# A change to a kernel

A Trainium2 kernel in Tile. Each change is traced through the code before it is run; then its result is given, and at the end why.

## The inputs

From the reference program:

~~~python
kernel_name = 'mk_conv_attn_hybrid_d4_conv_nchw96_1eb0de'
~~~

The reference program's inputs, by name, type and shape:

~~~text
x: float32 [4, 96, 64, 64]
L0_conv_in_norm_g: float32 [96]
L0_conv_in_norm_b: float32 [96]
L0_conv_in_proj_w: float32 [384, 96]
L0_conv_conv_w: float32 [192, 1, 3, 3]
L0_conv_conv_b: float32 [192]
L0_conv_x_proj_w: float32 [4, 38, 192]
L0_conv_dt_w: float32 [4, 192, 6]
L0_conv_dt_b: float32 [4, 192]
L0_conv_A_logs: float32 [768, 16]
L0_conv_Ds: float32 [768]
L0_conv_out_norm_g: float32 [192]
L0_conv_out_norm_b: float32 [192]
L0_conv_out_proj_w: float32 [96, 192]
L1_conv_weight: float32 [96, 96, 3, 3]
L1_conv_bias: float32 [96]
L1_conv_offset_w: float32 [18, 96, 3, 3]
L1_conv_offset_b: float32 [18]
L1_conv_mask_w: float32 [9, 96, 3, 3]
L1_conv_mask_b: float32 [9]
L2_attn_w1: float32 [192, 96]
L2_attn_bn1_gamma: float32 [192]
L2_attn_bn1_beta: float32 [192]
L2_attn_bn1_mean: float32 [192]
L2_attn_bn1_var: float32 [192]
L2_attn_r: float32 [192, 192]
L2_attn_i: float32 [192, 192]
L2_attn_rb: float32 [192]
L2_attn_ib: float32 [192]
L2_attn_w2: float32 [96, 192]
L2_attn_bn2_gamma: float32 [96]
L2_attn_bn2_beta: float32 [96]
L2_attn_bn2_mean: float32 [96]
L2_attn_bn2_var: float32 [96]
L2_ffn_W1: float32 [384, 96]
L2_ffn_b1: float32 [384]
L2_ffn_W2: float32 [96, 384]
L2_ffn_b2: float32 [96]
L3_attn_Wqkv: float32 [96, 288]
L3_attn_bqkv: float32 [288]
L3_attn_Wff: float32 [96, 96]
L3_attn_bff: float32 [96]
L3_ffn_W1: float32 [384, 96]
L3_ffn_b1: float32 [384]
L3_ffn_W2: float32 [96, 384]
L3_ffn_b2: float32 [96]
~~~

## The kernel

This version passes the check below. Parts that the changes do not touch are left out, as marked.

~~~python
from contextlib import ExitStack
import numpy as np
import concourse.bass as bass
import concourse.tile as tile
from concourse import mybir
F32 = mybir.dt.float32
F16 = mybir.dt.float16
BF16 = mybir.dt.bfloat16
F8 = mybir.dt.float8e5
I32 = mybir.dt.int32
U32 = mybir.dt.uint32
AF = mybir.ActivationFunctionType
ALU = mybir.AluOpType
PSUM = bass.MemoryType.PSUM
# ... lines 15 to 19 left out
T = 1024
NT = L // T
CH = 512
NCH = L // CH
# ... lines 24 to 33 left out
def prepare(x, **w):
# ... lines 35 to 130 left out
    head = np.arange(96) // 16
# ... lines 132 to 158 stand in the diff
        self.ends[engine] = max(self.ends[engine], ready) + us
        return self.ends[engine]
    def queue(self, step, ready):
        end = ready
# ... lines 163 to 165 left out
        ends = [end]
        for engine in (DVE, POOL):
            if step.work[engine]:
                ends.append(self.add(engine, step.work[engine], end))
# ... lines 170 to 225 stand in the diff
            self.over = True
            return False
        self.piped = step is None or step is BLOCKED
        if isinstance(step, Step):
            self.ready = net.clock.queue(step, net.clock.now())
        return step is not BLOCKED
class Net:
    def __init__(self, ctx, tc, ins):
# ... lines 234 to 236 left out
        self.dram = ctx.enter_context(tc.tile_pool(name="scratch", bufs=1, space=DRAM))
        self.psum = ctx.enter_context(tc.tile_pool(name="mm", bufs=3, space=PSUM))
# ... lines 239 to 248 left out
        self.minus_one = self.const.tile([128, 1], F32, name="minus_one")
# ... lines 250 to 256 stand in the diff
        self.nc.sync.dma_start(t, src)
        return t
# ... lines 259 to 269 stand in the diff
        last = {}
        why = mybir.DependencyInfo(mybir.DependencyClass.NoSync, mybir.DependencyReason.DATA)
        for ins in list(self.nc.cur_bb.bb.instructions):
            if not ins.is_executable:
                continue
            if ins.engine in last:
                self.tc.add_manual_dep(ins, last[ins.engine], why, reason="program order")
# ... lines 277 to 282 left out
        yield cost(act=1.9)
# ... lines 284 to 286 left out
        yield cost(dve=2.2)
# ... lines 288 to 292 left out
        st = pool.tile([C, NCH, 6], F32, name=f"gnst{key}", tag="gnst")
# ... lines 294 to 299 left out
        yield cost(dve=0.4)
# ... lines 301 to 303 left out
        yield cost(pe=0.3)
# ... lines 305 to 310 left out
        yield cost(dve=1.6)
# ... lines 312 to 314 left out
        yield cost(pe=0.3)
# ... lines 316 to 318 left out
    def centred(self, x, cen, dst, key, pool, bias=None):
# ... lines 320 to 322 left out
        def chain(j):
            cs = slice(j * CH, (j + 1) * CH)
            pc = self.mm(f"lnc{key}_{j}", C)
            nc.tensor.matmul(pc, lhsT=cen, rhs=x[:, cs], start=True, stop=True)
            sq = pool.tile([C, CH], F32, name=f"lnq{key}_{j}", tag="lnq", bufs=2)
            d, view = dst(j)
            if bias is None:
                nc.scalar.activation(sq, pc, AF.Square)
                nc.scalar.copy(d, view(pc))
            else:
                nc.scalar.activation(sq, pc, AF.Square, bias=bias)
                nc.scalar.activation(d, view(pc), AF.Identity, bias=bias)
            yield cost(pe=0.7, act=1.2)
            nc.tensor.matmul(
                var, lhsT=self.selv96[:C, j, :], rhs=sq, start=(j == 0), stop=(j == NCH - 1)
            )
            yield cost(pe=0.7)
        yield from pipe(self, (chain(j) for j in range(NCH)), 2)
# ... lines 341 to 353 left out
    def __init__(self, b, k, step, g, i, q):
        self.b, self.k, self.step, self.g, self.i = b, k, step, g, i
        self.s = i + 4 * q
        self.back = k >= 2
        self.j = NT - 1 - step if self.back else step
        self.n = 8 * g + self.s
        self.key = f"{b}_{k}_{self.j}_{g}_{self.s}"
        self.first_of_block = i == 0 and q == 0
        self.first_of_step = self.first_of_block and g == 0
        self.ts = slice(self.j * T, (self.j + 1) * T)
    def along(self, t):
        return t[:, ::-1] if self.back else t
class Layer0:
    def __init__(self, ctx, net, x1):
        self.net, self.x1 = net, x1
# ... lines 369 to 381 left out
        with tc.tile_pool(name="l0prep", bufs=1) as tp:
# ... lines 383 to 389 left out
        self.u_d = [dram.tile([DI, L], F32, name=f"u{b}") for b in range(B)]
        self.z_d = [dram.tile([DI, L], F32, name=f"z{b}") for b in range(B)]
        self.de_d = [dram.tile([KG, DI, L], F32, name=f"de{b}") for b in range(B)]
        self.du_d = [dram.tile([KG, 3, DI, L], BF16, name=f"du{b}") for b in range(B)]
# ... lines 394 to 400 stand in the diff
        net = self.net
        tc, nc, ins = net.tc, net.nc, net.ins
        with tc.tile_pool(name=f"l0u{b}", bufs=1) as up:
            us = []
            yield from self.inputs(b, up, us)
            with tc.tile_pool(name=f"l0b{b}", bufs=1) as sm:
# ... lines 407 to 411 left out
                yield wait(4.0)
                xdbl = {}
                def chains():
                    yield self.projected(b, 0, us, xp_a, xp_c, sm, xdbl)
                    for j in range(NCH):
                        for ks in ((1,), (0, 1), (3,), (2, 3), (0,), (2,)):
# ... lines 418 to 424 stand in the diff
        xc = up.tile([128, L], F32, name=f"xc{b}", tag="xc")
        us += [xa, xa.rearrange("p (h w) -> p w h", w=W), xc]
# ... lines 427 to 432 left out
        with tc.tile_pool(name=f"l0a{b}", bufs=1) as big:
# ... lines 434 to 436 left out
    def normed_rows(self, b, x, pad, rows, as_rows):
        net = self.net
        tc, nc = net.tc, net.nc
        with tc.tile_pool(name=f"l0n{b}", bufs=2) as sm:
            for edge in (pad[:, 0, :], pad[:, PW - 1, :], pad[:, :, 0], pad[:, :, PW - 1]):
                nc.gpsimd.memset(edge, 0.0)
            yield wait(4.0)
# ... lines 444 to 458 left out
            def chain(j):
                pb = net.spread(rs, j, C, f"0_{b}")
                yield cost(pe=0.9, holds=1)
                r = rows(pad, j)
                nc.vector.tensor_mul(r, r, as_rows(pb))
                yield cost(dve=0.7)
                nc.scalar.activation(r, r, AF.Identity, scale=net.vec(V_ING, C), bias=net.vec(V_INB, C))
                yield cost(act=0.8)
            yield from pipe(self.net, (chain(j) for j in range(NCH)), 3)
    def convolved(self, b, pad, xa, xc, rows, as_rows):
        net = self.net
        tc, nc, ins = net.tc, net.nc, net.ins
        with tc.tile_pool(name=f"l0i{b}", bufs=1) as sm:
# ... lines 472 to 475 left out
            yield wait(4.0)
            xct_v = xc.rearrange("p (w h) -> p h w", h=H)
            def chain(j):
                cs = slice(j * CH, (j + 1) * CH)
                r0 = j * NR
                for g in range(2):
# ... lines 482 to 495 left out
                    else:
                        nc.scalar.activation(xc[:64, cs], pp[:64], AF.Silu, bias=net.vec(V_CBC, 64))
                        nc.scalar.activation(
                            xct_v[64:, r0 : r0 + NR, :],
                            as_rows(pp[64:]),
                            AF.Silu,
# ... lines 502 to 508 stand in the diff
                    nc.tensor.matmul(pz, lhsT=wz[:, c0 : c0 + n], rhs=rows(pad, j), start=True, stop=True)
                    zt = sm.tile([128, CH], F32, name=f"zt{g}_{b}_{j}", tag=f"zt{g}")
# ... lines 511 to 514 left out
                for c0, n, zt in zts:
# ... lines 516 to 523 stand in the diff
        cs = slice(j * CH, (j + 1) * CH)
# ... lines 525 to 538 left out
    def steps(self, b, ks, j, us, dtw, sm, xdbl):
        net = self.net
        nc = net.nc
        cs = slice(j * CH, (j + 1) * CH)
        tk = f"{b}_{j}_" + "".join(str(k) for k in ks)
# ... lines 544 to 549 stand in the diff
            o, m = (pd[64 * q : 64 * q + 64], slice(128, DI)) if both else (pd, slice(0, 128))
            rows = slice(64, 64 + R + 1) if h else slice(2 * NS, 2 * NS + R + 1)
            nc.tensor.matmul(o, lhsT=dtw[rows, q, m], rhs=xdbl[q, j][rows], start=True, stop=True)
        ex = tile_of("ex", 3)
        nc.scalar.activation(ex, pd, AF.Abs)
        nc.scalar.activation(ex, ex, AF.Exp, scale=-1.0)
        lw, w1 = tile_of("lw", 1), tile_of("w1", 1)
# ... lines 557 to 569 stand in the diff
                rl.rearrange("p (w h) -> p w h", h=H),
                us[1][:, j * NR : (j + 1) * NR, :],
            )
        else:
            nc.gpsimd.tensor_mul(ex, rl, us[2 if both else 0][:, cs])
# ... lines 575 to 581 stand in the diff
        nc.gpsimd.tensor_sub(ex, ex, du[:, 0, :])
        yield cost(pool=1.3)
# ... lines 584 to 595 stand in the diff
# ... lines 596 to 604 left out
# ... lines 605 to 611 stand in the diff
                    (u.b, u.k, both, 2 * u.j + h) in self.ready for both in (False, True) for h in range(2)
# ... lines 613 to 615 left out
            if n == 0:
                while loaded < ahead:
                    self.fetch(units[loaded], units[loaded - 1] if loaded else None)
# ... lines 619 to 639 stand in the diff
        b, k, j, g, ts = u.b, u.k, u.j, u.g, u.ts
        c0 = 64 * g
        halves = [slice(j * T + h * CH, j * T + (h + 1) * CH) for h in range(2)]
        if u.first_of_step:
            u.bc = sp.tile([128, 2, T], F32, name=f"bc{u.key}", tag="bc")
# ... lines 645 to 648 left out
                u.state = sp.tile([128, DI // D8], F32, name=f"st{u.key}", tag="st")
# ... lines 650 to 653 left out
        if u.first_of_block:
            u.du = []
            for q in range(2):
# ... lines 657 to 671 stand in the diff
        nc.scalar.dma_start(u.da, src.unsqueeze(0).to_broadcast([NS, D8, T]))
    def decay(self, u):
        u.decayed = self.net.clock.add(ACT, 1.15, 0.0)
        a = u.k * (DI // D8) + u.n
        self.net.nc.scalar.activation(u.da, u.da, AF.Exp, scale=self.al[:, a : a + 1])
# ... lines 677 to 688 left out
    def recur(self, u):
        nc, clock = self.net.nc, self.net.clock
# ... lines 691 to 697 stand in the diff
        )
    def keep(self, u):
        if u.step < NT - 1:
            self.net.clock.add(ACT, 0.2, self.scanned[1])
            last = 0 if u.back else T - 1
# ... lines 703 to 729 stand in the diff
        u.sums["yb"] = self.sp.tile([128, CH], F32, name=f"yb{u.key}", tag="yb", bufs=1)
        self.net.clock.add(ACT, 0.6, 0.0)
        self.net.nc.scalar.copy(u.sums["yb"], u.sums["py"])
    def store(self, u):
        yb = u.sums["yb"]
        c0 = 64 * u.g
        for h in range(2):
            hs = slice(u.j * T + h * CH, u.j * T + (h + 1) * CH)
            self.net.nc.sync.dma_start(self.y_d[u.b][u.k][c0 : c0 + 64, hs], yb[64 * h : 64 * h + 64])
        if u.back and u.g == NG - 1:
            self.summed.add((u.b, u.k, u.j))
    def behind(self, b):
        net = self.net
        tc, nc, ins = net.tc, net.nc, net.ins
        HB = 2
        while not all((b, 3, j) in self.summed for j in range(NT)):
# ... lines 746 to 749 left out
        ):
            cen_a, cen_c, wo_a, wo_c = (net.load(q, big) for q in ("cen_a", "cen_c", "wo_a", "wo_c"))
            for j0 in range(NCH - HB, -1, -HB):
                if j0 % (NCH // 2) == NCH // 2 - HB:
# ... lines 754 to 760 left out
                    yield wait(4.0)
# ... lines 762 to 768 left out
                def centred(i):
# ... lines 770 to 776 left out
                    yield wait(5.0)
# ... lines 778 to 781 left out
                    for g, (o, c0, n) in enumerate(((ca, 0, 128), (cc, 128, D2))):
# ... lines 783 to 790 left out
                        nc.tensor.matmul(
# ... lines 792 to 795 left out
# ... lines 796 to 802 stand in the diff
                net.hold(-1)
                def gated(i):
# ... lines 805 to 824 left out
                    yield cost(pool=2.6, new=True)
# ... lines 826 to 838 stand in the diff
        tc, nc = net.tc, net.nc
        self.tables = [net.dram.tile([GE, 4 * C], F32, name=f"table{q}") for q in range(2)]
        self.views = [t.rearrange("(y x) d -> y x d", x=GW) for t in self.tables]
    def cleared(self):
        tc, nc = self.net.tc, self.net.nc
        with tc.tile_pool(name="l1z", bufs=1, side="right") as zp:
# ... lines 845 to 847 left out
            for v in self.views:
                for lo in (0, GW - 2):
                    nc.sync.dma_start(v[lo : lo + 2].rearrange("y x d -> x y d"), zero)
                    yield wait(6.0)
                    nc.sync.dma_start(v[:, lo : lo + 2], zero)
                    yield wait(6.0)
    def image(self, b):
        tc = self.net.tc
        with tc.tile_pool(name=f"l1i{b}", bufs=1, side="right") as ix:
# ... lines 857 to 862 left out
        net = self.net
        tc, nc = net.tc, net.nc
        with tc.tile_pool(name=f"l1o{b}", bufs=1, side="right") as keep:
# ... lines 866 to 868 left out
    def offsets(self, b, om):
        net = self.net
        tc, nc = net.tc, net.nc
        with tc.tile_pool(name=f"l1a{b}", bufs=1, side="right") as pre:
# ... lines 873 to 878 left out
            yield wait(4.0)
# ... lines 880 to 896 left out
            def chunk(j):
                r0 = j * NR
                po = net.mm(f"po{b}_{j}", 27)
                for k in range(9):
                    dy, dx = divmod(k, 3)
                    nc.tensor.matmul(
# ... lines 903 to 906 left out
# ... lines 907 to 916 stand in the diff
                    nc.tensor.transpose(pt[:, q, :], x[:, 128 * t : 128 * t + 128], net.ident[:C, :C])
                pix = pre.tile([128, 4, C], F32, name=f"pix{b}_{j}", tag="pix", bufs=2)
                nc.scalar.copy(pix, pt)
                pm = net.mm(f"pm{b}_{j}")[:, : 4 * 27].rearrange("p (q c) -> p q c", c=27)
# ... lines 921 to 935 stand in the diff
        with tc.tile_pool(name=f"l1p{b}", bufs=1, side="right") as pre:
            base = net.load("base", pre)
            yield wait(4.0)
# ... lines 939 to 977 left out
    def sample(self, b, idx, wt):
        net = self.net
        tc, nc = net.tc, net.nc
        with tc.tile_pool(name=f"l1g{b}", bufs=1, side="right") as gp:
            wdc = gp.tile([C, 9, C], F32, name=f"wdc{b}", tag="wdc")
# ... lines 983 to 988 stand in the diff
                g = gp.tile([128, 9, 4 * C], F32, name=f"g{key}", tag="g", bufs=2)
                for k in range(9):
# ... lines 991 to 996 left out
                    yield cost(pool=1.3, wait=5.0 * (k == 8))
# ... lines 998 to 1000 left out
# ... lines 1001 to 1007 stand in the diff
                    sts[j] = gp.tile([C, 9, 256], F32, name=f"st{b}_{j}", tag="st")
                st = sts[j]
# ... lines 1010 to 1035 stand in the diff
        self.net = net
        wp = ctx.enter_context(tc.tile_pool(name="l2w", bufs=1))
        self.dft1, self.idft1 = (net.load(q, wp) for q in ("dft1", "idft1"))
        self.rbib = wp.tile([65, DI], F32, name="rbib")
        for q in range(2):
            nc.sync.dma_start(self.rbib[64 * q : 64 * q + 1], ins["rbib"][q : q + 1])
        self.w1 = wp.tile([C + 1, DI], F32, name="w1e")
        nc.sync.dma_start(self.w1[:C], ins["w1"])
        self.rows = wp.tile([128, DI], F32, name="rows")
        for q in range(2):
            nc.sync.dma_start(self.rows[64 * q : 64 * q + 64], ins["rdid"][q : q + 1].partition_broadcast(64))
        self.w2 = wp.tile([C + 1, 2, C], F32, name="w2e")
        nc.sync.dma_start(self.w2[:C], ins["w2"])
        self.yt = wp.tile([C + 1, 8, 64], F32, name="yt")
    def prepare(self, tp):
        net = self.net
# ... lines 1052 to 1058 left out
        yield wait(6.0)
# ... lines 1060 to 1068 left out
        yield cost(dve=1.6)
# ... lines 1070 to 1075 left out
        yield cost(dve=1.6)
    def one_matrix(self, d, matrix, key):
        nc = self.net.nc
        def chain(c0):
            pt = self.net.mm(f"f{key}_{c0}").rearrange("p (c j) -> p c j", j=64)
            for c in range(8):
                for part in range(2):
                    nc.tensor.matmul(
                        pt[64 * part : 64 * part + 64, c, :],
                        lhsT=d[:, :, c0 + c],
                        rhs=matrix[:, 64 * part : 64 * part + 64],
                        start=True,
                        stop=True,
                    )
                if c == 3:
                    yield cost(pe=0.8, holds=1)
            nc.scalar.copy(d[:, :, c0 : c0 + 8], pt.rearrange("p c j -> p j c"))
            yield cost(pe=0.8, act=0.7)
        yield from pipe(self.net, (chain(c0) for c0 in range(0, C, 8)), 2)
    def run(self, b, t):
        net = self.net
        tc, nc = net.tc, net.nc
        with tc.tile_pool(name=f"l2b{b}", bufs=1) as big:
# ... lines 1099 to 1106 left out
    def half(self, key, g, tv, t, pool, big):
        net = self.net
# ... lines 1109 to 1112 left out
        def hidden(m):
# ... lines 1114 to 1125 left out
            if m == 0:
                for p in (0, 64):
# ... lines 1128 to 1134 stand in the diff
            nc.sync.dma_start(m2, net.ins["dft2"][:, k : k + 4, :])
            yield wait(5.0, new=True)
# ... lines 1137 to 1141 left out
        yield from pipe(self.net, (second(k) for k in range(0, 64, 4)), 4)
        yield from self.one_matrix(d, self.idft1, f"2_{key}")
        to = t.rearrange("c (n1 n2) -> c n2 n1", n2=64)
# ... lines 1145 to 1151 stand in the diff
            yt = self.yt
            nc.scalar.copy(yt[:C], pt)
# ... lines 1154 to 1163 stand in the diff
    )
    rs = net.rstd
    def chain(j):
        cs = slice(j * CH, (j + 1) * CH)
        pb = net.spread(rs, j, C, key)
# ... lines 1169 to 1175 stand in the diff
        self.net, self.n = net, n
        wp = ctx.enter_context(tc.tile_pool(name=f"f{n}w", bufs=1))
        self.w1 = wp.tile([C, 4 * C], F8, name=f"w1q{n}")
        self.w2 = wp.tile([128, 3, C], F8, name=f"w2q{n}")
        q = wp.tile([128, 4], F8, name=f"bq{n}")
        nc.vector.tensor_copy(q[:, 0:3], net.vecs[:, b1 : b1 + 3], saturate=False)
        nc.vector.tensor_copy(q[:, 3:4], net.vecs[:, b2 : b2 + 1], saturate=False)
        self.bias = wp.tile([128, 4], F32, name=f"bias{n}")
        nc.vector.tensor_copy(self.bias, q)
    def prepare(self, tp):
        net, n = self.net, self.n
        w1, w2 = net.load(f"f{n}w1", tp), net.load(f"f{n}w2", tp)
        yield wait(6.0)
        net.nc.gpsimd.tensor_copy(self.w1, w1, saturate=False)
        net.nc.gpsimd.tensor_copy(self.w2, w2, saturate=False)
        yield cost(pool=1.5)
    def run(self, b, t):
        net, n = self.net, self.n
        tc, nc = net.tc, net.nc
        with tc.tile_pool(name=f"fb{n}_{b}", bufs=1) as big, tc.tile_pool(name=f"fs{n}_{b}", bufs=2) as pool:
# ... lines 1196 to 1228 stand in the diff
        wp = ctx.enter_context(net.tc.tile_pool(name="l3w", bufs=1))
        self.wkv, self.wqT, self.wff, self.heads = (net.load(q, wp) for q in ("wkv", "wqT", "wff", "heads"))
    def run(self, b, t):
        net = self.net
        tc, nc = net.tc, net.nc
        with tc.tile_pool(name=f"l3b{b}", bufs=1) as big, tc.tile_pool(name=f"l3s{b}", bufs=2) as pool:
# ... lines 1235 to 1239 left out
            def keys_and_values(m):
                pk = net.mm(f"pk{b}_{m}")[:, : 2 * C].rearrange("p (s c) -> p s c", c=C)
                nc.tensor.matmul(pk, lhsT=tl[:, 128 * m : 128 * m + 128], rhs=self.wkv, start=True, stop=True)
                kv = pool.tile([128, 2, C], F32, name=f"kv{b}_{m}", tag="kv", bufs=3)
                nc.scalar.copy(kv, pk)
# ... lines 1245 to 1251 stand in the diff
            yield cost(dve=0.3)
# ... lines 1253 to 1262 left out
            def chunk(j):
                cs = slice(j * CH, (j + 1) * CH)
                po = net.mm(f"p3{b}_{j}", C)
                nc.tensor.matmul(po, lhsT=m2, rhs=tl[:, cs], start=True, stop=True)
# ... lines 1267 to 1273 stand in the diff
        self.ffn2 = Ffn(ctx, net, 2, V_F2B1, V_F2B2)
        self.ffn3 = Ffn(ctx, net, 3, V_F3B1, V_F3B2)
        self.attn = LinearAttention(ctx, net)
        self.fourier = Fourier(ctx, net)
    def prepare(self):
        with self.net.tc.tile_pool(name="l23t", bufs=1) as tp:
            for layer in (self.ffn2, self.ffn3, self.fourier):
                yield from layer.prepare(tp)
    def image(self, b):
        net = self.net
        while b not in self.net.sampled:
            yield BLOCKED
        with net.tc.tile_pool(name=f"t{b}", bufs=1) as tp:
            t = tp.tile([C, L], F32, name=f"t{b}", tag="t")
            net.nc.sync.dma_start(t, self.x2[b])
            yield wait(4.0)
# ... lines 1290 to 1296 left out
    net.x1 = x1
def layer1(net, x1, x2):
    net.x2 = x2
def layers23(net, x2, out):
    with ExitStack() as ctx:
        l0 = Layer0(ctx, net, net.x1)
        l1 = Layer1(ctx, net, net.x1, x2)
        def ends():
            yield from l0.before(0)
            l23 = Layers23(ctx, net, x2, out)
            yield from l23.prepare()
            yield from l0.before(1)
            yield from l0.before(2)
            yield from l0.before(3)
            for b in range(B):
                yield from l23.image(b)
        def middle():
            yield from l1.cleared()
# ... lines 1315 to 1324 stand in the diff
            if not go():
                clock.own += 0.5
        for goes in l0.scan():
# ... lines 1328 to 1330 left out
            if clock.own is not None:
                clock.ends[DVE] = max(clock.ends[DVE], clock.own)
# ... lines 1333 to 1338 stand in the diff
def kernel(**inputs):
# ... lines 1340 to 1349 left out
        net = Net(ctx, tc, ins)
# ... lines 1351 to 1358 left out
~~~

## The check

Each version is built for the chip and then run in the instruction-level simulator with its race detector on. The run must end, and the outputs must be finite and agree with the reference within bounds. A version can fail by a data race, a semaphore race, a deadlock, NaN or inf, wrong values, a read of memory that it has not written, or a refusal by the build. The simulator fills memory that was never written with NaN and refuses most reads of bytes that still belong to an earlier tile. Tile gives a tile its slot at its first write; tiles of one tag take their slots in the order in which the code first writes them, while other ready work may be reordered; a deadlock over slots is found when the kernel is built.

## Change 1, to the kernel above

~~~diff
--- before.py
+++ after.py
@@ -132,27 +132,32 @@
     a["heads"] = ((head[:, None] == head[None]) * 0.25).astype(f)
     return a
 class Step:
-    def __init__(self, work, wait=0.0, holds=0, new=False):
+    def __init__(self, work, wait=0.0, holds=0, new=False, takes="", frees=""):
         self.work, self.wait, self.holds, self.new = work, wait, holds, new
-def cost(pe=0.0, dve=0.0, act=0.0, pool=0.0, holds=0, new=False, wait=0.0):
-    return Step((pe, dve, act, pool), wait, holds, new)
-def wait(us, new=False):
-    return Step((0.0,) * 4, us, 0, new)
-NOTHING = wait(0.0)
+        self.takes, self.frees = takes.split(), frees.split()
+def cost(pe=0.0, dve=0.0, act=0.0, pool=0.0, **more):
+    return Step((pe, dve, act, pool), **more)
+def wait(us=0.0, **more):
+    return Step((0.0,) * 4, us, **more)
+NOTHING = wait()
 BLOCKED = object()
 PE, DVE, ACT, POOL = range(4)
 AHEAD = (1.0, 1.5, 3.0, 2.0)
-BESIDE = 5.0
+BESIDE = 6.0
 class Clock:
     def __init__(self):
         self.ends = [0.0] * 4
         self.own = 0.0
-        self.beside = 0.0
+        self.idle, self.beside = 0.0, 0.0
     def now(self):
         return self.ends[DVE] if self.own is None else self.own
-    def has_room(self, work):
+    def has_room(self, work, ready):
         now = self.now()
+        idle = self.idle if self.own is None else self.own
         if self.own is None and work[DVE] and self.beside >= BESIDE:
+            return False
+        first = next((e for e in (PE, ACT, DVE, POOL) if work[e]), None)
+        if ready > (now if first is None else max(self.ends[first], idle)):
             return False
         return all(not w or e <= now + a for w, e, a in zip(work, self.ends, AHEAD))
     def add(self, engine, us, ready):
@@ -170,56 +175,63 @@
         self.beside += step.work[DVE]
         return max(ends) + step.wait
 class Chain:
-    def __init__(self, steps, number, ready):
-        self.steps, self.number, self.ready = steps, number, ready
-        self.done, self.holds, self.new = 0, 0, True
-        self.kind = steps.gi_code.co_name
-def pipe(net, chains, width, every=1):
+    def __init__(self, steps, ready):
+        self.steps, self.ready = steps, ready
+        self.done, self.holds, self.new, self.takes = 0, 0, True, []
+        self.kind = steps.gi_code
+def pipe(net, chains, width, every=0, **tiles):
     chains, active = iter(chains), []
     clock, known, more = net.clock, net.known, True
-    end, started = clock.now(), 0
+    end, free = clock.now(), tiles
     while True:
         if more and len(active) < width:
             steps = next(chains, None)
             if steps is None:
                 more = False
             else:
-                active.append(Chain(steps, started, clock.now()))
-                started += 1
+                active.append(Chain(steps, clock.now()))
                 continue
         if not active:
             break
         for n, chain in enumerate(active):
-            if chain.ready > clock.now() or (chain.new and not net.has_bank()):
+            if chain.new and not net.has_bank():
                 continue
-            if any(a.done <= chain.done + every * (chain.number - a.number) for a in active[:n]):
+            if any(a.done <= chain.done + every for a in active[:n]):
                 continue
-            if clock.has_room(known.get((chain.kind, chain.done), (1.0,) * 4)):
+            if not all(free[tag] for tag in chain.takes):
+                continue
+            if clock.has_room(known.get((chain.kind, chain.done), (1.0,) * 4), chain.ready):
                 break
         else:
             yield BLOCKED
             continue
+        for tag in chain.takes:
+            free[tag] -= 1
         step = next(chain.steps, None)
         if step is None:
             net.hold(-chain.holds)
             active.remove(chain)
             end = max(end, chain.ready)
             continue
+        for tag in step.frees:
+            free[tag] += 1
         known[chain.kind, chain.done] = step.work
         chain.ready = clock.queue(step, chain.ready)
         chain.done += 1
         net.hold(step.holds - chain.holds)
-        chain.holds, chain.new = step.holds, step.new
+        chain.holds, chain.new, chain.takes = step.holds, step.new, step.takes
         yield None
     yield wait(max(0.0, end - clock.now()))
 class Stream:
     def __init__(self, net, work):
         self.net, self.work, self.ready, self.over, self.piped = net, work, 0.0, False, False
+        self.held = 0
     def step(self):
         net = self.net
+        net.stream = self
         if self.over or self.ready > net.clock.now():
             return False
-        if not self.piped and not (net.has_bank() and net.clock.has_room((1.0,) * 4)):
+        if not self.piped and not (net.has_bank() and net.clock.has_room((1.0,) * 4, self.ready)):
             return False
         step = next(self.work, False)
         if step is False:
@@ -250,7 +262,8 @@
         nc.vector.memset(self.minus_one, -1.0)
         self.exp_and_log()
         self.sampled = set()
-        self.clock, self.known, self.held = Clock(), {}, 0
+        self.clock, self.known, self.streams, self.stream = Clock(), {}, [], None
+        self.own_banks = None
     def load(self, name, pool, tag=None):
         src = self.ins[name]
         t = pool.tile(list(src.shape), F32, name="w_" + name, tag=tag or "w_" + name)
@@ -259,11 +272,14 @@
     def vec(self, col, n=128, p0=0):
         return self.vecs[p0 : p0 + n, col : col + 1]
     def mm(self, name, p=128):
-        return self.psum.tile([128, CH], F32, name=name, tag="mm")[:p]
+        own = self.own_banks and self.stream is self.streams[0]
+        return (self.own_banks if own else self.psum).tile([128, CH], F32, name=name, tag="mm")[:p]
     def has_bank(self):
-        return self.held < 3
+        if self.own_banks:
+            return self.stream.held < (5 if self.stream is self.streams[0] else 3)
+        return sum(stream.held for stream in self.streams) < 3
     def hold(self, n):
-        self.held += n
+        self.stream.held += n
     def exp_and_log(self):
         self.nc.scalar.preload_act_table_set("natural_log_exp_and_others")
     def in_program_order(self):
@@ -394,7 +410,8 @@
         self.bc_d = [dram.tile([KG, 2 * NS, L], F32, name=f"bcd{b}") for b in range(B)]
         self.y_d = [dram.tile([KG, DI, L], F32, name=f"y{b}") for b in range(B)]
         self.sp = ctx.enter_context(tc.tile_pool(name="l0s", bufs=2))
-        self.ps = ctx.enter_context(tc.tile_pool(name="l0q", bufs=1, space=PSUM))
+        self.banks = ctx.enter_context(ExitStack())
+        self.ps = self.banks.enter_context(tc.tile_pool(name="l0q", bufs=1, space=PSUM))
         self.ready, self.summed = set(), set()
         self.scanned = (0.0, 0.0)
     def before(self, b):
@@ -418,7 +435,7 @@
                             yield self.steps(b, ks, j, us, dtw, sm, xdbl)
                         if j + 1 < NCH:
                             yield self.projected(b, j + 1, us, xp_a, xp_c, sm, xdbl)
-                yield from pipe(self.net, chains(), 4, every=3)
+                yield from pipe(self.net, chains(), 5, every=2, ex=3, lw=1, rl=2, du=2)
     def inputs(self, b, up, us):
         tc, nc, ins = self.net.tc, self.net.nc, self.net.ins
         xa = up.tile([128, L], F32, name=f"xa{b}", tag="xa")
@@ -502,7 +519,7 @@
                             bias=net.vec(V_CBC, 64, 64),
                         )
                     net.exp_and_log()
-                    yield cost(pe=1.5, act=4.0, new=True)
+                    yield cost(pe=1.5, act=4.0, new=True, takes="zt" if g else "")
                 zts = []
                 for g, (c0, n) in enumerate(((0, 128), (128, D2))):
                     pz = net.mm(f"pz{g}_{b}_{j}", n)
@@ -516,8 +533,8 @@
                     nc.sync.dma_start(self.z_d[b][c0 : c0 + n, cs], zt[:n])
                 nc.sync.dma_start(self.u_d[b][:128, cs], xa[:, cs])
                 nc.sync.dma_start(self.u_d[b][128:, cs], xc[:64, cs])
-                yield NOTHING
-            yield from pipe(self.net, (chain(j) for j in range(NCH)), 2, every=7)
+                yield wait(frees="zt")
+            yield from pipe(self.net, (chain(j) for j in range(NCH)), 2, zt=1)
     def projected(self, b, j, us, xp_a, xp_c, sm, xdbl):
         net = self.net
         nc = net.nc
@@ -544,6 +561,7 @@
         both = len(ks) == 2
         def tile_of(name, bufs):
             return sm.tile([128, CH], F32, name=f"{name}{tk}", tag=name, bufs=bufs)
+        yield wait(new=True, takes="ex lw")
         pd = net.mm(f"pd{tk}")
         for k in ks:
             h, q = divmod(k, 2)
@@ -557,13 +575,13 @@
         nc.scalar.activation(lw, ex, AF.Ln, bias=net.one)
         nc.scalar.activation(w1, ex, AF.Identity, bias=net.one)
         nc.scalar.activation(w1, w1, AF.Identity, bias=net.minus_one)
-        yield cost(pe=1.8 if both else 0.9, act=3.4, holds=1)
+        yield cost(pe=1.8 if both else 0.9, act=3.4, holds=1, takes="rl")
         rl = tile_of("rl", 2)
         nc.vector.scalar_tensor_tensor(rl, pd, 0.0, lw, ALU.max, ALU.add)
         nc.gpsimd.tensor_sub(w1, w1, ex)
         yield cost(dve=0.7, pool=1.35)
         nc.vector.tensor_sub(rl, rl, w1)
-        yield cost(dve=1.4)
+        yield cost(dve=1.4, frees="lw")
         if not both and ks[0] % 2:
             nc.gpsimd.tensor_mul(
                 ex.rearrange("p (w h) -> p w h", h=H),
@@ -575,7 +593,7 @@
         parts = ((0, 64, ks[0], 128), (64, 128, ks[1], 128)) if both else ((0, 128, ks[0], 0),)
         for p0, p1, k, c0 in parts:
             nc.sync.dma_start(self.de_d[b][k][c0 : c0 + p1 - p0, cs], rl[p0:p1])
-        yield cost(pool=1.4)
+        yield cost(pool=1.4, takes="du", frees="rl")
         du = sm.tile([128, 3, CH], BF16, name=f"du{tk}", tag="du", bufs=2)
         nc.scalar.copy(du[:, 0, :], ex)
         yield cost(act=0.6)
@@ -584,12 +602,12 @@
         nc.scalar.copy(du[:, 1, :], ex)
         yield cost(act=0.6)
         nc.vector.tensor_sub(du[:, 2, :], ex, du[:, 1, :])
-        yield cost(dve=1.2)
+        yield cost(dve=1.2, frees="ex")
         for p0, p1, k, c0 in parts:
             dst = self.du_d[b][k][:, c0 : c0 + p1 - p0, cs]
             nc.sync.dma_start(dst.rearrange("s c t -> c s t"), du[p0:p1])
         self.ready.update((b, k, both, j) for k in ks)
-        yield NOTHING
+        yield wait(frees="du")
     def scan(self):
         units = [
             Unit(b, k, step, g, i, q)
@@ -605,7 +623,7 @@
         clock = self.net.clock
         def at(m):
             return units[m] if 0 <= m < len(units) else None
-        for n in range(len(units) + 6):
+        for n in range(len(units) + 7):
             for m in range(loaded, min(n + ahead + 1, len(units))):
                 u = units[m]
                 while not all(
@@ -619,21 +637,22 @@
                     loaded += 1
                 self.decay(at(0))
                 self.inflow(at(0))
-            if n % 2 == 0 and at(n - 4) is not None:
-                self.total(at(n - 4), at(n - 3))
-            for stage, m in ((self.inflow, n + 1), (self.decay, n + 1)):
+            if n % 2 == 1 and at(n - 5) is not None:
+                self.total(at(n - 5), at(n - 4))
+            for stage, m in ((self.inflow, n + 1), (self.decay, n + 1), (self.keep, n - 1)):
                 if at(m) is not None:
                     stage(at(m))
             if loaded < len(units):
                 self.fetch(units[loaded], units[loaded - 1])
                 loaded += 1
-            for stage, m in ((self.keep, n - 1), (self.recur, n), (self.weigh, n - 1)):
+            for stage, m in ((self.recur, n), (self.weigh, n - 2)):
                 if at(m) is not None:
                     stage(at(m))
-            if n % 2 == 1 and at(n - 5) is not None and at(n - 5).i == 3:
-                self.settle(at(n - 5))
             if n % 2 == 0 and at(n - 6) is not None and at(n - 6).i == 3:
-                self.store(at(n - 6))
+                self.settle(at(n - 6))
+            if n % 2 == 1 and at(n - 7) is not None and at(n - 7).i == 3:
+                self.store(at(n - 7))
+            clock.idle = self.scanned[1]
             yield True
     def fetch(self, u, before):
         sp, nc = self.sp, self.net.nc
@@ -657,15 +676,14 @@
                 t = sp.tile([96, T], BF16, name=f"du{u.key}_{q}", tag=f"du{q}")
                 nc.scalar.dma_start(t, self.du_d[b][k][:, c0 + 32 * q : c0 + 32 * q + 32, ts])
                 u.du.append(t)
-            u.add = None
-            if k == 0 or u.back:
-                u.add = sp.tile([128, CH], F32, name=f"ad{u.key}", tag="ad", bufs=1)
-                src = self.y_d[b][k - 2] if u.back else self.u_d[b]
-                for h in range(2):
-                    nc.scalar.dma_start(u.add[64 * h : 64 * h + 64], src[c0 : c0 + 64, halves[h]])
-            u.sums = {}
+            u.sums = {"add": None}
         else:
-            u.du, u.add, u.sums = before.du, before.add, before.sums
+            u.du, u.sums = before.du, before.sums
+        if u.i == 1 and u.s == 1 and (k == 0 or u.back):
+            add = u.sums["add"] = sp.tile([128, CH], F32, name=f"ad{u.key}", tag="ad", bufs=1)
+            src = self.y_d[b][k - 2] if u.back else self.u_d[b]
+            for h in range(2):
+                nc.scalar.dma_start(add[64 * h : 64 * h + 64], src[c0 : c0 + 64, halves[h]])
         self.net.clock.add(ACT, 0.6, self.scanned[1])
         u.da = sp.tile([128, T], F32, name=f"da{u.key}", tag="da", bufs=5)
         src = self.de_d[b][k][c0 + D8 * u.s : c0 + D8 * u.s + D8, ts]
@@ -691,7 +709,7 @@
         clock.add(DVE, 1.22, u.spread)
         self.scanned = (self.scanned[1], clock.add(DVE, 2.33, u.decayed))
         nc.vector.tensor_mul(u.db, u.db, u.bc[:, 0, :])
-        u.hh = self.sp.tile([128, T], F32, name=f"hh{u.key}", tag="hh", bufs=3)
+        u.hh = self.sp.tile([128, T], F32, name=f"hh{u.key}", tag="hh", bufs=6)
         first = 0.0 if u.step == 0 else u.state[:, u.n : u.n + 1]
         nc.vector.tensor_tensor_scan(
             u.along(u.hh), u.along(u.da), u.along(u.db), first, ALU.mult, ALU.add
@@ -703,27 +721,26 @@
             self.net.nc.scalar.copy(u.state[:, u.n : u.n + 1], u.hh[:, last : last + 1])
     def weigh(self, u):
         u.weighed = self.net.clock.add(POOL, 2.45, self.scanned[0])
-        u.hc = self.sp.tile([128, T], F32, name=f"hc{u.key}", tag="hc", bufs=3)
-        self.net.nc.gpsimd.tensor_mul(u.hc, u.hh, u.bc[:, 1, :])
+        self.net.nc.gpsimd.tensor_mul(u.hh, u.hh, u.bc[:, 1, :])
     def total(self, u, v):
         nc = self.net.nc
         self.net.clock.add(PE, 1.6, max(u.weighed, v.weighed))
         if u.i == 0:
             py = u.sums["py"] = self.ps.tile([128, CH], F32, name=f"py{u.key}", tag="py")
-            if u.add is not None:
+            if u.sums["add"] is not None:
                 m = self.net.ident if u.back else self.skip[:, u.g, :]
                 for q in range(4):
                     qs = slice(32 * q, 32 * q + 32)
-                    nc.tensor.matmul(py[qs], lhsT=m[:, qs], rhs=u.add, start=True, stop=False)
+                    nc.tensor.matmul(py[qs], lhsT=m[:, qs], rhs=u.sums["add"], start=True, stop=False)
         py = u.sums["py"]
-        for q, hc in enumerate((u.hc, v.hc)):
+        for q, hc in enumerate((u.hh, v.hh)):
             for h in range(2):
                 p0 = 64 * h + 32 * q
                 nc.tensor.matmul(
                     py[p0 : p0 + 32],
                     lhsT=self.fold[:, u.i, :],
                     rhs=hc[:, h * CH : (h + 1) * CH],
-                    start=u.add is None and u.i == 0,
+                    start=u.sums["add"] is None and u.i == 0,
                     stop=(u.i == 3),
                 )
     def settle(self, u):
@@ -796,7 +813,7 @@
                             stop=(i == HB - 1 and g == 1),
                         )
                         yield cost(pe=0.7, new=True)
-                yield from pipe(self.net, (centred(i) for i in range(HB)), 3, every=2)
+                yield from pipe(self.net, (centred(i) for i in range(HB)), 2)
                 rstd = op.tile([8, CH], F32, name=f"rs{b}_{j0}", tag="rs", bufs=1)
                 nw = op.tile([8, CH], F32, name=f"nw{b}_{j0}", tag="nw", bufs=1)
                 yield from net.inv_sqrt_steps(rstd, var, nw, 8)
@@ -826,13 +843,13 @@
                     po = net.mm(f"po{b}_{j}", C)
                     nc.tensor.matmul(po, lhsT=wo_a, rhs=ca[:, i, :], start=True, stop=False)
                     nc.tensor.matmul(po, lhsT=wo_c, rhs=cc[:, i, :], start=False, stop=True)
-                    yield cost(pe=1.4, holds=1)
+                    yield cost(pe=1.4, holds=1, takes="xo")
                     xo = op.tile([C, CH], F32, name=f"xo{b}_{j}", tag="xo", bufs=1)
                     nc.vector.tensor_add(xo, po, xr)
                     yield cost(dve=0.7)
                     nc.sync.dma_start(self.x1[b][:, cs], xo)
-                    yield NOTHING
-                yield from pipe(self.net, (gated(i) for i in range(HB)), 4, every=2)
+                    yield wait(frees="xo")
+                yield from pipe(self.net, (gated(i) for i in range(HB)), 2, xo=1)
 class Layer1:
     def __init__(self, ctx, net, x1, x2):
         self.net, self.x1, self.x2 = net, x1, x2
@@ -907,10 +924,10 @@
                         stop=(k == 8),
                     )
                     if k in (2, 5):
-                        yield cost(pe=1.5, holds=1)
+                        yield cost(pe=1.5, holds=1, takes="oc" if k == 5 else "")
                 oc = pre.tile([27, CH], F32, name=f"oc{b}_{j}", tag="oc")
                 nc.scalar.activation(oc, po, AF.Identity, bias=net.vec(V_OMB, 27))
-                yield cost(pe=1.5, act=0.7, new=True)
+                yield cost(pe=1.5, act=0.7, new=True, takes="pix")
                 pt = net.mm(f"pt{b}_{j}")[:, : 4 * C].rearrange("p (q c) -> p q c", c=C)
                 for q in range(4):
                     t = 4 * j + q
@@ -921,15 +938,15 @@
                 for q in range(4):
                     nc.tensor.transpose(pm[:, q, :], oc[:, 128 * q : 128 * q + 128], net.ident[:27, :27])
                 nc.scalar.copy(om[:, 4 * j : 4 * j + 4, :], pm)
-                yield cost(pe=1.6, act=0.8)
+                yield cost(pe=1.6, act=0.8, frees="oc")
                 for q in range(4):
                     dy, dx = divmod(q, 2)
                     for r in range(2):
                         y0 = 2 + r0 + r - dy
                         dst = v[y0 : y0 + 7 : 2, 2 - dx : 2 - dx + W, q * C : (q + 1) * C]
                         nc.sync.dma_start(dst.rearrange("t w d -> w t d"), pix[64 * r : 64 * r + 64])
-                yield NOTHING
-            yield from pipe(self.net, (chunk(j) for j in range(NCH)), 3, every=3)
+                yield wait(frees="pix")
+            yield from pipe(self.net, (chunk(j) for j in range(NCH)), 3, oc=1, pix=2)
     def positions(self, b, om, idx, wt):
         net = self.net
         tc, nc = net.tc, net.nc
@@ -983,6 +1000,7 @@
             nc.sync.dma_start(wdc, net.ins["wdc"])
             sts = {}
             def tile_of_pixels(t):
+                yield wait(takes="g")
                 key = f"{b}_{t}"
                 j, q = divmod(t, 2)
                 cs = slice(j * 256, (j + 1) * 256)
@@ -1001,7 +1019,7 @@
                 yield cost(dve=4.5)
                 s1 = g[:, :, : 2 * C]
                 nc.vector.tensor_add(s1, s1, g[:, :, 2 * C :])
-                yield cost(dve=2.1)
+                yield cost(dve=2.1, takes="s2" if q else "s2 st")
                 s2 = gp.tile([128, 9, C], F32, name=f"s2{key}", tag="s2")
                 nc.vector.tensor_add(s2, s1[:, :, :C], s1[:, :, C:])
                 if q == 0:
@@ -1010,26 +1028,27 @@
                 if q == 1:
                     xr = gp.tile([C, 256], F32, name=f"xr1_{b}_{j}", tag="xr")
                     nc.sync.dma_start(xr, self.x1[b][:, cs])
-                yield cost(dve=1.2, new=True)
+                yield cost(dve=1.2, new=True, frees="g")
                 for k0 in (0, 3, 6):
                     pt = net.mm(f"ps{key}_{k0}", C)[:, : 3 * 128].rearrange("p (k t) -> p k t", t=128)
                     for k in range(3):
                         nc.tensor.transpose(pt[:, k, :], s2[:, k0 + k, :], net.ident)
                     nc.scalar.copy(st[:, k0 : k0 + 3, 128 * q : 128 * q + 128], pt)
-                    yield cost(pe=1.0, act=0.5, new=True)
+                    yield cost(pe=1.0, act=0.5, new=True, frees="s2" if k0 == 6 else "")
                 if q == 0:
                     return
                 po = net.mm(f"pd{b}_{j}", C)[:, :256]
                 for k in range(9):
                     nc.tensor.matmul(po, lhsT=wdc[:, k, :], rhs=st[:, k, :], start=(k == 0), stop=(k == 8))
                     if k % 3 == 2:
-                        yield cost(pe=1.1, holds=1)
+                        last = k == 8
+                        yield cost(pe=1.1, holds=1, takes="xo" if last else "", frees="st" if last else "")
                 xo = gp.tile([C, 256], F32, name=f"xo1_{b}_{j}", tag="xo")
                 nc.vector.scalar_tensor_tensor(xo, po, net.vec(V_L1B, C), xr, ALU.add, ALU.add)
                 yield cost(dve=0.5)
                 nc.sync.dma_start(self.x2[b][:, cs], xo)
-                yield NOTHING
-            yield from pipe(self.net, (tile_of_pixels(t) for t in range(4 * NCH)), 4, every=9)
+                yield wait(frees="xo")
+            yield from pipe(self.net, (tile_of_pixels(t) for t in range(4 * NCH)), 4, g=2, s2=1, st=1, xo=1)
 class Fourier:
     def __init__(self, ctx, net):
         tc, nc, ins = net.tc, net.nc, net.ins
@@ -1128,7 +1147,7 @@
                     first = d[p : p + 1, 0, :]
                     nc.vector.tensor_add(first, first, self.rbib[p : p + 1, ch])
             yield cost(dve=0.6)
-        yield from pipe(self.net, (hidden(m) for m in range(0, 64, 4)), 2)
+        yield from pipe(self.net, (hidden(m) for m in range(0, 64, 4)), 3)
         yield from self.one_matrix(d, self.dft1, f"1_{key}")
         def second(k):
             m2 = pool.tile([128, 4, 128], F32, name=f"m2{key}_{k}", tag="m2", bufs=4)
@@ -1145,7 +1164,7 @@
         def last(m):
             m2 = pool.tile([128, 8, 64], F32, name=f"i2{key}_{m}", tag="m2", bufs=4)
             nc.sync.dma_start(m2, net.ins["idft2"][:, m : m + 8, :])
-            yield wait(5.0, new=True)
+            yield wait(5.0, new=True, takes="yt")
             pt = net.mm(f"yp{key}_{m}", C).rearrange("p (q k) -> p q k", k=64)
             for q in range(8):
                 nc.tensor.matmul(pt[:, q, :], lhsT=d[:, m + q, :], rhs=m2[:, q, :], start=True, stop=True)
@@ -1154,10 +1173,10 @@
             yield cost(pe=1.1, act=0.6, new=True)
             po = net.mm(f"o{key}_{m}", C).rearrange("p (q k) -> p q k", k=64)
             nc.tensor.matmul(po, lhsT=self.w2[:, g, :], rhs=yt, start=True, stop=True)
-            yield cost(pe=0.8, holds=1)
+            yield cost(pe=0.8, holds=1, frees="yt")
             nc.vector.tensor_add(to[:, m : m + 8, :], to[:, m : m + 8, :], po)
             yield cost(dve=1.25)
-        yield from pipe(self.net, (last(m) for m in range(0, 64, 8)), 3, every=2)
+        yield from pipe(self.net, (last(m) for m in range(0, 64, 8)), 4, yt=1)
 def normed(net, t, tl, key, pool):
     yield from net.centred(
         t, net.cen96, lambda j: (tl[:C, j * CH : (j + 1) * CH], plain), key, pool
@@ -1169,7 +1188,7 @@
         yield cost(pe=0.9, holds=1)
         net.nc.vector.tensor_mul(tl[:C, cs], tl[:C, cs], pb)
         yield cost(dve=0.7)
-    yield from pipe(net, (chain(j) for j in range(NCH)), 2)
+    yield from pipe(net, (chain(j) for j in range(NCH)), 3)
 class Ffn:
     def __init__(self, ctx, net, n, b1, b2):
         nc, tc = net.nc, net.tc
@@ -1196,33 +1215,34 @@
             tl = big.tile([C, L], F32, name=f"fl{n}_{b}", tag="tl")
             yield from normed(net, t, tl, f"f{n}_{b}", pool)
             def chunk(j):
+                yield wait(takes="xq")
                 cs = slice(j * CH, (j + 1) * CH)
                 key = f"f{n}_{b}_{j}"
                 xq = pool.tile([C, CH], F8, name=f"xq{key}", tag="xq")
                 nc.gpsimd.tensor_copy(xq, tl[:, cs], saturate=False)
-                yield cost(pool=0.8, new=True)
+                yield cost(pool=0.8, new=True, takes="h16")
                 h16 = pool.tile([128, 3, CH], F16, name=f"h16{key}", tag="h16")
-                h8 = pool.tile([128, 3, CH], F8, name=f"h8{key}", tag="h8")
                 for g in range(3):
                     ph = net.mm(f"ph{key}_{g}")
                     nc.tensor.matmul(ph, lhsT=self.w1[:, 128 * g : 128 * g + 128], rhs=xq, start=True, stop=True)
                     nc.scalar.copy(h16[:, g], ph)
-                yield cost(pe=1.6, act=1.8)
+                yield cost(pe=1.6, act=1.8, frees="xq")
                 for g in range(3):
                     nc.scalar.activation(h16[:, g], h16[:, g], AF.Relu, bias=self.bias[:, g : g + 1])
-                yield cost(act=2.1)
+                yield cost(act=2.1, takes="h8")
+                h8 = pool.tile([128, 3, CH], F8, name=f"h8{key}", tag="h8")
                 nc.gpsimd.tensor_copy(h8, h16, saturate=False)
-                yield cost(pool=1.5, new=True)
+                yield cost(pool=1.5, new=True, takes="o16", frees="h16")
                 po = net.mm(f"po{key}", C)
                 for g in range(3):
                     nc.tensor.matmul(po, lhsT=self.w2[:, g, :], rhs=h8[:, g], start=(g == 0), stop=(g == 2))
                 o16 = pool.tile([C, CH], F16, name=f"o16{key}", tag="o16")
                 nc.scalar.copy(o16, po)
                 nc.scalar.activation(o16, o16, AF.Identity, bias=self.bias[:C, 3:4])
-                yield cost(pe=1.6, act=1.3)
+                yield cost(pe=1.6, act=1.3, frees="h8")
                 nc.vector.tensor_add(t[:, cs], t[:, cs], o16)
-                yield cost(dve=1.0)
-            yield from pipe(self.net, (chunk(j) for j in range(NCH)), 3, every=2)
+                yield cost(dve=1.0, frees="o16")
+            yield from pipe(self.net, (chunk(j) for j in range(NCH)), 4, xq=2, h16=2, h8=2, o16=2)
 class LinearAttention:
     def __init__(self, ctx, net):
         self.net = net
@@ -1245,7 +1265,7 @@
                 yield cost(pe=0.45, act=0.4)
                 nc.tensor.matmul(pa, lhsT=kv[:, 1, :], rhs=kv[:, 0, :], start=(m == 0), stop=(m == 31))
                 yield cost(pe=0.4)
-            yield from pipe(self.net, (keys_and_values(m) for m in range(32)), 2)
+            yield from pipe(self.net, (keys_and_values(m) for m in range(32)), 3)
             vk = pool.tile([C, C], F32, name=f"vk{b}", tag="vk")
             nc.vector.tensor_mul(vk, pa, self.heads)
             net.hold(-1)
@@ -1267,7 +1287,7 @@
                 yield cost(pe=0.7, holds=1)
                 nc.vector.scalar_tensor_tensor(t[:, cs], po, net.vec(V_BFF, C), t[:, cs], ALU.add, ALU.add)
                 yield cost(dve=0.8)
-            yield from pipe(self.net, (chunk(j) for j in range(NCH)), 2)
+            yield from pipe(self.net, (chunk(j) for j in range(NCH)), 3)
 class Layers23:
     def __init__(self, ctx, net, x2, out):
         self.net, self.x2, self.out = net, x2, out
@@ -1315,10 +1335,10 @@
             for b in range(B):
                 yield from l0.behind(b)
                 yield from l1.image(b)
-        streams = [Stream(net, ends()), Stream(net, middle())]
+        streams = net.streams = [Stream(net, ends()), Stream(net, middle())]
         clock = net.clock
         def go():
-            return any([stream.step() for stream in streams])
+            return any([stream.step() for stream in reversed(streams)])
         def alone():
             if clock.own is None:
                 clock.own = max(clock.ends)
@@ -1333,6 +1353,8 @@
                 clock.own = None
             while go():
                 pass
+        l0.banks.close()
+        net.own_banks = ctx.enter_context(net.tc.tile_pool(name="own", bufs=5, space=PSUM))
         while not all(stream.over for stream in streams):
             alone()
         net.in_program_order()
~~~

### Trace

1. Hunks in order.
 - `Step` gains `takes`/`frees`; `Clock.has_room` gains `ready`.
 - `pipe` gets a constant lag `every` and counters `**tiles`; bank holds become per stream.
 - `mm` may draw from `own_banks` (PSUM, 5 banks).
 - `l0q` moves into `self.banks`.
 - `steps`: one more yield, tags ex/lw/rl/du, width 5, `every=2`.
 - Convolution: tag zt. Scan: stages shifted, `hh` 6 slots, `hc` removed, `ad` fetched later.
 - `behind`, offsets, sample, Fourier, Ffn and attention: new widths, counters or both.
 - End of `layers23`: `l0q` closed, pool `own` opened.

2. Signatures. `cost(pool=1.3, wait=5.0 * (k == 8))` now puts `wait` into `**more`, then `Step(work, wait=...)`. `wait(5.0, new=True, takes="yt")` gives `Step(work, 5.0, new=True, takes="yt")`. Both bind. `mm` with `own_banks` None short-circuits before `self.streams[0]`.

3. `hh` in place. `recur(m)` writes at trip m, `keep` reads the last column at m+1, and `weigh` overwrites at m+2. Is `keep` always emitted before `weigh`? Yes: `(self.keep, n - 1)` and `(self.weigh, n - 2)`. Unit 0 has recur at 0, keep at 1, weigh at 2. `total` at odd n takes units n-5 and n-4: trip 5 takes units 0 and 1, weighed at trips 2 and 3.
 Slots: unit 6 needs the slot of unit 0, whose last read was at trip 5; unit 7 needs that of unit 1, also read at trip 5. Six slots are just enough for both parities. Bytes: hh grows by 3 x 4096 per partition and hc gives back 3 x 4096.

4. `py`, `yb` and the tail. For unit m (even, i=3), total is at m+5, settle at even trip m+6, and the next block's `py` is first written by total at m+7. With one py buffer, `settle` precedes the write. `store` runs at m+7, and the next `settle` at m+14. With `range(len(units) + 7)`, the last m = len-2 needs trip len+5, which lies inside. The last total is at len+3.

5. `ad`, one buffer, now fetched with the unit i=1, q=0, which is m+2 of its block. Is it fetched before use? Total of the block's first pair is at m+5; unit m+2 is fetched `ahead` trips early. Next block: unit m+10 is fetched at m+10-ahead, and the old tile is last read by total at m+5, which stands earlier in the trip than fetch. That needs ahead ≤ 5. The `da` tag with bufs=5 has unit n+ahead fetched before `recur(n)` in a trip, so the version that passes must have ahead ≤ 4. The key `sums["add"]` exists from the first unit, and the dict is shared by `before.sums`.

6. `steps` in the pipe. Does a chain read `xdbl[q, j]` before `projected` has written it? The matmul now runs with done = 1, and the rule needs the earlier chain's done > 1+2, so at least 4. Before, it ran at done = 0 with a lag of 3, again at least 4. For reuse, `projected(j+1)` starts once all older chains have done ≥ 3, and each read xdbl while moving from done 1 to 2. Both directions hold.
 Tags: `ex` taken first, freed after the last `tensor_sub` into du; `lw` (covering w1) freed after `tensor_sub(rl, rl, w1)`; `rl` freed after its DMA and the GpSimd products; `du` freed after its DMA. Counts 3, 1, 2, 2 match the bufs.

7. Other counters. Convolution: zt is taken before the two tiles and freed after their DMAs. Ffn: xq, h16, h8, o16 are each taken before the first write and freed after the last reader, with pool bufs 2. Fourier `last`: `yt` is one constant tile, taken before `copy(yt[:C], pt)` and freed after the matmul reading it; m2 has 4 buffers for width 4. `kv` has 3 for width 3. `lnq` has 2 for width 2.
 Accumulations into `var` and `pa` keep chain order between equal steps, since a later chain needs an earlier one with strictly larger done; `start` therefore comes first.

8. Sample. g=2, s2, st, xo follow allocation and last read. `xr` has no counter: chain t+2 writes it at its s2 step. That step waits for s2 from t+1, whose s2 step waited for st, freed at k=8 of chain t. Chain t's `scalar_tensor_tensor` on DVE is then its next step, and the pipe scans the older chain first with the same DVE room test. The older read is emitted first.

9. Offsets and banks during the scan. Chain A at `pt` needs a bank; B and C may each hold `po`, B waiting for oc. If `ends` then holds one bank across steps needing more, the sum is 3 and neither stream moves. Is it met? `offsets(b)` follows `behind(b)`, which waits for every `summed` of image b, by then about 384 scan units long. `ends` needs `sampled` to enter image b, so it most likely sits blocked with nothing held. This is possible, not shown; several hold lines are left out.

10. The switch. `l0.banks.close()` runs after the scan's last store. As far as the printed lines show, PSUM has `mm` (3 banks) and `l0q`; closing l0q leaves 5 banks, and `own` takes 5: 8 in all, the 8 banks of 2 KiB per partition that the Trainium skill states. Can a bank that `ends` still holds in `mm` starve `middle`, which now counts only its own holds? It would need `middle` to hold two and ask for a third while `ends` keeps one. `middle` most likely waits for the last `summed` almost until the scan's end and holds fewer than two banks at the switch. The window is short.

11. New operands. GpSimd multiplies `u.hh` by `u.bc`, both SBUF fp32; PE reads `hh` from SBUF as it read hc. No GpSimd access to PSUM is added. Lags shortened in `gated` and `hidden` touch tags in left-out lines, which stay undecided.

12. Weighing. No certain fault was found. The riskiest new access is the in-place `tensor_mul(u.hh, u.hh, u.bc[:, 1, :])`, closed by keep at n-1 before weigh at n-2 and by `bufs=6`. The remaining risk is a slot deadlock from bank counting at offsets or at the switch. The forecast is that the version passes.

Verdict before the run: it passes the check (chance of passing: 66 in 100).

### Result

The version passed the check. It also gave the right result on a Trainium2 chip.

## Why change 1 passed

A near version deadlocked:

~~~text
DeadlockException: Deadlock detected!
Tile py0_3_3_0_0_3501 (needed by I-3502, InstMatmult from kernel.py::735) is waiting for a slot of tag 'py' of pool 'l0q' (bufs=1); all of that tag's slots are held by py0_1_3_2_0_3351.
Tile ad0_3_3_1_0_3483 (needed by I-3484, InstDMACopy from kernel.py::684) is waiting for a slot of tag 'ad' of pool 'l0s' (bufs=1); all of that tag's slots are held by ad0_3_3_0_0_3329.
If the tiles on a line above must be live at the same time, raise bufs= for their tag or give some of them another tag.
  line 1370, in kernel: with tile.TileContext(nc) as tc, ExitStack() as ctx:
~~~

From that version to this one (the hunks that bear on the fault; one other is left out):

~~~diff
--- before.py
+++ after.py
@@ -677,13 +677,12 @@
                 nc.scalar.dma_start(t, self.du_d[b][k][:, c0 + 32 * q : c0 + 32 * q + 32, ts])
                 u.du.append(t)
-            u.add = None
-            if k == 0 or u.back:
-                u.add = sp.tile([128, CH], F32, name=f"ad{u.key}", tag="ad", bufs=1)
-                src = self.y_d[b][k - 2] if u.back else self.u_d[b]
-                for h in range(2):
-                    nc.scalar.dma_start(u.add[64 * h : 64 * h + 64], src[c0 : c0 + 64, halves[h]])
-            u.sums = {}
+            u.sums = {"add": None}
         else:
-            u.du, u.add, u.sums = before.du, before.add, before.sums
+            u.du, u.sums = before.du, before.sums
+        if u.i == 1 and u.s == 1 and (k == 0 or u.back):
+            add = u.sums["add"] = sp.tile([128, CH], F32, name=f"ad{u.key}", tag="ad", bufs=1)
+            src = self.y_d[b][k - 2] if u.back else self.u_d[b]
+            for h in range(2):
+                nc.scalar.dma_start(add[64 * h : 64 * h + 64], src[c0 : c0 + 64, halves[h]])
         self.net.clock.add(ACT, 0.6, self.scanned[1])
         u.da = sp.tile([128, T], F32, name=f"da{u.key}", tag="da", bufs=5)
@@ -729,9 +728,9 @@
         if u.i == 0:
             py = u.sums["py"] = self.ps.tile([128, CH], F32, name=f"py{u.key}", tag="py")
-            if u.add is not None:
+            if u.sums["add"] is not None:
                 m = self.net.ident if u.back else self.skip[:, u.g, :]
                 for q in range(4):
                     qs = slice(32 * q, 32 * q + 32)
-                    nc.tensor.matmul(py[qs], lhsT=m[:, qs], rhs=u.add, start=True, stop=False)
+                    nc.tensor.matmul(py[qs], lhsT=m[:, qs], rhs=u.sums["add"], start=True, stop=False)
         py = u.sums["py"]
         for q, hc in enumerate((u.hh, v.hh)):
@@ -742,5 +741,5 @@
                     lhsT=self.fold[:, u.i, :],
                     rhs=hc[:, h * CH : (h + 1) * CH],
-                    start=u.add is None and u.i == 0,
+                    start=u.sums["add"] is None and u.i == 0,
                     stop=(u.i == 3),
                 )
~~~

The tightest place is `ad`, with `bufs=1`. Let a block start at unit m. This change moves its first `total`, the only reader of `ad`, to trip m+5, and the previous block's `settle` to trip m+4, after `fetch` in that trip.

In the near version the next block's `ad` was fetched with unit m+8. `ahead` is not printed, but it must be four: with three or fewer no ring would close here, and with five or more the kernel before, which passed, would have closed the same ring. So the DMA is emitted in trip m+4, before that `settle`; both are on ACT, and `in_program_order` keeps their order there. This gives a ring:
- the DMA for `ad0_3_3_1_0_3483` waits for `ad0_3_3_0_0_3329`, which the matmuls of I-3502's block must read;
- those wait for `py`, held by `py0_1_3_2_0_3351`;
- its `settle` is queued on ACT behind the DMA.

`if u.i == 1 and u.s == 1` moves the fetch to unit m+10, so trip m+6, after both `settle` and `total`; it still precedes its own use, the next block's first `total` at m+13. The shared `u.sums["add"]` hands the tile to `total`.

The rule, from the message and from code order: a one-slot tile's next first write must not stand ahead, on its queue, of work that its release needs. The kernel before the change had `total` at m+4, ahead of `fetch`, and `settle` at m+3.

The trace in hindsight. The forecast was right. Step 5 decided it, though step 12 named `hh` the riskiest; step 5 tested only `total`, not the ACT `settle` in the ring.

False: step 3, "Six slots are just enough": five would keep emission order, since unit 5 is written in trip 5 after `total` has read unit 0. Step 8, "the same DVE room test": `has_room` gets each chain's own `chain.ready` and work, so older-first is not proven.

Step 5's "must have ahead ≤ 4" is a guess on a left-out line: a `da` fetch emitted before `recur(n)` makes no ring by itself. The bound does hold, but for another reason: with five the kernel before would have closed the `ad` ring. The bound for `ad` of 5 is right.

Steps 9 and 10 rested on left-out holds and likelihood; the pass settles both doubts for this build, as it does step 11's tags.

To carry over. When pipeline stages shift by a trip, recount for each one-slot tile whether its next first write is emitted after its last reader and after every release that this reader waits for on the same queue. Include other tags' slots, as `py` and `settle` here.
